# A change to a kernel

A Trainium2 kernel in raw Bass. Each change is traced through the code before it is run; then its result is given, and at the end why.

## The inputs

From the reference program:

~~~python
kernel_name = 'mk_macaron_d1_jaxref_r8_c119d0'
~~~

The reference program's inputs, by name, type and shape:

~~~text
L0_attn_hidden_states: float32 [4, 512, 256]
L0_attn_wq_a: float32 [256, 64]
L0_attn_q_a_norm_w: float32 [64]
L0_attn_wq_b: float32 [64, 2048]
L0_attn_wkv_a: float32 [256, 128]
L0_attn_kv_a_norm_w: float32 [64]
L0_attn_wkv_b: float32 [64, 2048]
L0_attn_wo: float32 [1024, 256]
L0_ffn_gate_kernel: float32 [256, 8]
L0_ffn_w0_kernel: float32 [8, 256, 512]
L0_ffn_w1_kernel: float32 [8, 256, 512]
L0_ffn_wo_kernel: float32 [8, 512, 256]
~~~

## The kernel

This version passes the check below. Parts that the changes do not touch are left out, as marked.

~~~python
import math
from contextlib import ExitStack
import numpy as np
import concourse.bass as bass
from concourse import mybir
F32 = mybir.dt.float32
F32R = mybir.dt.float32r
I32 = mybir.dt.int32
U32 = mybir.dt.uint32
ALU = mybir.AluOpType
ACT = mybir.ActivationFunctionType
AX = mybir.AxisListType
P = 128
B, S, D = 4, 512, 256
T = B * S
# ... lines 16 to 20 left out
GN = 2
# ... lines 22 to 31 left out
NH, HD, ROPE = 16, 64, 64
HALF = ROPE // 2
PAIRS = NH // 2
SCALE = (HD + ROPE) ** -0.5
NPAIR = B * PAIRS
# ... lines 37 to 39 left out
F32R_SHARED = 8 * S + PT_WORDS + B * GT * HD + 4 * 3 * P
BY_ACT, BY_DVE = (2, 3, 6), (0, 1, 4, 5, 7)
# ... lines 42 to 86 left out
class Steps:
    def __init__(self, eng, sem):
        self.eng, self.sem, self.done = eng, sem, 0
    def step(self, ins):
        ins.then_inc(self.sem, 1)
        self.done += 1
    def settle(self):
        self.eng.wait_ge(self.sem, self.done)
def build(nc, x_in, wq_a, qn_w, wq_rope, wq_in, wkv_a, kvn_w, wk_in, wv_in, wo, gate, w0, w1, wout, const, ids_in, out):
    xs = nc.dram_tensor("rows_by_expert", [E * REGION + SPARE * P, ROW], F32, kind="Internal").ap()
    xd = nc.dram_tensor("x_after_moe", [T, D], F32, kind="Internal").ap()
    invd = nc.dram_tensor("inverse_sums", [NPAIR, 2 * S], F32, kind="Internal").ap()
    atd = nc.dram_tensor("attended_transposed", [B * PAIRS * P, S], F32, kind="Internal").ap()
    ctx = ExitStack()
    with ctx:
        def sb(name, shape, dt=F32):
            return ctx.enter_context(nc.sbuf_tensor(name, shape, dt))
        def sem(name):
            return ctx.enter_context(nc.semaphore(name))
        def sems(name, n):
            return [sem(f"{name}{k}") for k in range(n)]
# ... lines 108 to 121 left out
        wpair = sb("query_weights", [P, PAIRS, 3, P])
        rows.append(wpair[:, :, :, :].rearrange("p a s n -> p (a s n)")[:, 0:GT * TOPK * ROW]
                    .rearrange("p (t k n) -> p t k n", t=GT, k=TOPK))
        wvo = sb("value_out_weights", [P, PAIRS, D])
# ... lines 126 to 207 left out
        rope_w = area(o, [PAIRS, 2, ROPE])
# ... lines 209 to 218 left out
        kEh, kOh, cq = (split_area(whi, k * B * S, [B, S]) for k in range(3))
        kEl, kOl = (split_area(wlo, k * B * S, [B, S]) for k in range(2))
        prob = [area(k * S, [S]) for k in range(4)]
        ropeA, ropeB, rope = (area((4 + k) * S, [S]) for k in range(3))
        raw, inv, att = ([area((7 + 2 * n + k) * S, [S]) for k in range(2)] for n in range(3))
        invT = area(13 * S, [P], 8)
        o = 0
        qh, ql = ([[split_area(split, o + (4 * k + 2 * par + hh) * S, [S]) for hh in range(2)] for par in range(2)]
                  for k in range(2))
        o += 8 * S
        pT = area(F32_SHARED + o, [10, GT, P])
        o += PT_WORDS
        values = area(F32_SHARED + o, [B, GT, HD])
        o += B * GT * HD
        wch, wcl = ([split_area(split, o + (2 * k + par) * 3 * P, [3, P]) for par in range(2)] for k in range(2))
        xTh, xTl = (split_area(parts, k * 3 * D, [3, KC, P]) for k in range(2))
        interTh, interTl = (split_area(parts, 6 * D + k * MLP, [MC, P]) for k in range(2))
        late = wraw[:, :, :].rearrange("p a n -> p (a n)")
        xprep = [late[:, u * GT * D:(u + 1) * GT * D].rearrange("p (a n) -> p a n", a=GT) for u in range(2)]
        m = 2 * GT * D
        xnT = late[:, m:m + KC * S].rearrange("p (c n) -> p c n", c=KC)
        psq = late[:, m:m + GT * 3 * HD].rearrange("p (t a n) -> p t a n", t=GT, a=3)
        m += KC * S
        proj, keys = (late[:, m + k * GT * 3 * HD:m + (k + 1) * GT * 3 * HD].rearrange("p (t n) -> p t n", t=GT) for k in range(2))
        m += 2 * GT * 3 * HD
        cqn = late[:, m:m + GT * P].rearrange("p (t n) -> p t n", t=GT)
        m += GT * P
        rt = [late[:, m + k * GT * HALF:m + (k + 1) * GT * HALF].rearrange("p (t n) -> p t n", t=GT) for k in range(4)]
        attl = [late[:, 0:PAIRS * S].rearrange("p (a n) -> p a n", a=PAIRS), area(F32_SHARED, [PAIRS, S])]
        x2group = [wlo_plain[:, 2 * B * S + k * GT * D:2 * B * S + (k + 1) * GT * D].rearrange("p (a n) -> p a n", a=GT)
                   for k in range(2)]
        xTr = [wvo[:, 0:KC * S // D, :].rearrange("p a n -> p (a n)").rearrange("p (c n) -> p c n", c=KC),
               area(F32_SHARED + PAIRS * S, [KC, S])]
        const_in, x_in_sem = sem("const_in"), sems("x_group_in", NG)
        attw_in, xd_copied = sem("attw_in"), sem("xd_copied")
        zrow_ready = sem("zrow_ready")
        own_v, own_a, own_p = sem("own_v"), sem("own_a"), sem("own_p")
        veps_ready, rstd_ready = sems("veps_ready", 3), sems("rstd_ready", 3)
        xn_ready, xn_psum = sems("xn_ready", 3), sems("xn_psum", 3)
        xn_sb0, xn_sb1 = sems("xn_sb_a", 3), sems("xn_sb_b", 3)
        xn_copied = sems("xn_copied", 2)
        logits_psum, diff_ready, e2_ready = sems("logits_psum", 2), sems("diff_ready", 2), sems("e2_ready", 2)
        mask_ready, ranks_psum = sems("mask_ready", 2), sems("ranks_psum", 2)
        slots_ready = sems("slots_ready", 2)
        scattered = [sems("scattered0_", 1), sems("scattered1_", 3)]
        x_rest_in = sem("x_rest_in")
        carry_ready, counts_psum, tables_ready, tails_zeroed = sems("carry_ready", 2), sems("counts_psum", 2), sems("tables_ready", 2), sems("tails_zeroed", 2)
        slots_in = [sems(f"slots_in{f}_", 3) for f in range(2)]
        w_in, whi_ready, wlo_ready = sems("expert_in", 2), sems("expert_high", 2), sems("expert_low", 2)
        outer_low_ready = sems("expert_outer_low", 2)
        xth_sb, ith_sb = sems("xt_high_sb", 2), sems("it_high_sb", 2)
        xt_psum, xt_sb = sems("xt_psum", 2), sems("xt_sb", 2)
        h0_psum, h1_psum = sems("h0_psum", 2), sems("h1_psum", 2)
        silu_ready, inter_ready = sems("silu_ready", 2), sems("inter_ready", 2)
        it_psum, it_sb = sems("it_psum", 2), sems("it_sb", 2)
        y_psum, y_sb = sems("y_psum", 2), sems("y_sb", 2)
        tag_sb = sems("tag_sb", 2)
        pool_issue = sem("pool_issue")
        added = [sems(f"added{f}_", 3) for f in range(2)]
        scaled_w, fold_psum = sem("scaled_w"), sem("fold_psum")
        folded_w, folded_v, wa_ready = sem("folded_w"), sem("folded_v"), sem("wa_ready")
        proj_psum, proj_sb, var2_ready, rms_ready = sem("proj_psum"), sem("proj_sb"), sem("var2_ready"), sem("rms_ready")
        keys_ready, kT_psum = sem("keys_ready"), sem("kT_psum")
        k_high, k_low, v_kept = sem("keys_high"), sem("keys_low"), sem("values_kept")
        wc_high, wcur_ready = (sem(f"query_weights_{k}") for k in ("high", "ready"))
        qa_psum, qb_psum, qz_psum = sem("qa_psum"), sem("qb_psum"), sem("qz_psum")
        turned_sb = sem("queries_turned")
        ropeA_sb, ropeB_sb, rope_ready = sem("ropeA_sb"), sem("ropeB_sb"), sem("rope_ready")
# ... lines 287 to 292 stand in the diff
        att_ready, att_stored = sem("att_ready"), sems("att_stored", 2)
        attl_in = sems("attl_in", 2)
        wo_psum, x2_ready, out_stored = sem("wo_psum"), sem("x2_ready"), sems("out_stored", 2)
        block = ctx.enter_context(nc.Block())
        def expert_steps(eng, step):
            step(0, 0)
            for k in (1, 2, 3):
                step(0, k)
            with eng.Fori(1, TILES // 3 - 1) as i:
                for k in (1, 2, 3):
                    step(i, k)
            for k in (1, 2):
                step(TILES // 3 - 1, k)
        def among(p, *these):
            return isinstance(p, int) and p in these
        def group_rows(f, g):
            t, n = GROUPS[f][g]
            return rows0[:, t:t + n, :, :] if f == 0 else rows[g % 3][:, 0:n, :, :]
        def group_slots(f, g):
            return slot[f][g if f == 0 else g % 3]
        def tile(k):
# ... lines 314 to 319 stand in the diff
            if k in BY_ACT:
                eng.wait_ge(pT_by_act, p * len(BY_ACT) + BY_ACT.index(k) + 1)
            else:
                eng.wait_ge(pT_by_dve, p * len(BY_DVE) + BY_DVE.index(k) + 1)
        def is_first(i, k):
            return isinstance(i, int) and (i, k) == (0, 0)
        def is_last(i, k):
            return isinstance(i, int) and 3 * i + k == TILES - 1
        @block.sync
        def _(sp):
            first = x_in[0].rearrange("(t p) d -> p t d", p=P)
            sp.dma_start(cst[:, 0:C_KCOS], const[:, 0:C_KCOS]).then_inc(const_in, 16)
            sp.dma_start(xall[:, 0:GN, :], first[:, 0:GN, :]).then_inc(x_in_sem[0], 16)
            sp.dma_start(ids[:, :], ids_in).then_inc(const_in, 16)
            sp.dma_start(gate_sb[:, :, :], gate.rearrange("(c p) e -> p c e", p=P)).then_inc(const_in, 16)
            sp.dma_start(xall[:, GN:GT, :], first[:, GN:GT, :]).then_inc(x_rest_in, 16)
            for g in range(1, NG):
                sp.dma_start(xall[:, g * GT:(g + 1) * GT, :],
                             x_in[g].rearrange("(t p) d -> p t d", p=P)).then_inc(x_in_sem[g], 16)
            def load_tables():
                sp.dma_start(cst[:, C_KCOS:C_ALL], const[:, C_KCOS:C_ALL]).then_inc(attw_in, 16)
                sp.dma_start(wproj[:, :, 0:2 * HD], wkv_a.rearrange("(c p) n -> p c n", p=P)).then_inc(attw_in, 16)
                sp.dma_start(wproj[:, :, 2 * HD:3 * HD], wq_a.rearrange("(c p) n -> p c n", p=P)).then_inc(attw_in, 16)
                for k in range(2):
                    rows_ = slice(k * HD, (k + 1) * HD)
                    sp.dma_start(norm_w[rows_, 0:1], qn_w.rearrange("(p a) -> p a", a=1)).then_inc(attw_in, 16)
                    sp.dma_start(norm_w[rows_, 1:2], kvn_w.rearrange("(p a) -> p a", a=1)).then_inc(attw_in, 16)
                sp.dma_start(kvn_row[:, :], kvn_w.rearrange("(a n) -> a n", a=1).to_broadcast([HD, HD])).then_inc(attw_in, 16)
            def load_head_weights():
                for k in range(2):
                    sp.dma_start(rope_w[k * HD:(k + 1) * HD].rearrange("p a h n -> p (a h n)"), wq_rope).then_inc(attw_in, 16)
                for to, w in ((qnT, wq_in), (knT, wk_in), (vT, wv_in)):
                    sp.dma_start(to.rearrange("p h n -> p (h n)"), w).then_inc(attw_in, 16)
            def load_output_weights():
                sp.dma_start(stage_o, wo.rearrange("(h v) n -> v h n", v=HD)).then_inc(attw_in, 16)
            def load_expert(f, e):
                to = wraw[:, bass.ds(e % 2, 1), :].rearrange("p a n -> p (a n)")
                for at, w, chunks, n in ((0, w0, KC, MLP), (KC * MLP, w1, KC, MLP), (2 * KC * MLP, wout, MC, D)):
                    sp.dma_start(to[:, at:at + chunks * n].rearrange("p (c n) -> p c n", c=chunks),
                                 w[bass.ds(e, 1)].rearrange("a (c p) n -> p (a c) n", p=P)).then_inc(w_in[f], 16)
            load_expert(0, 0)
            load_expert(0, 1)
            sp.dma_start(xd, x_in.rearrange("b s d -> (b s) d")).then_inc(xd_copied, 16)
            load_tables()
            load_output_weights()
            sp.wait_ge(zrow_ready, 2)
            for k in range(SPARE):
                at = E * REGION + k * P
                sp.dma_start(xs[at:at + P, :], zrow[:, :]).then_inc(tails_zeroed[0], 16)
            def moe(f):
                sp.wait_ge(tables_ready[f], 1)
                if f == 0:
                    for e in range(E // 2):
                        n = sp.value_load(cnt_i[0:1, e:e + 1], min_val=0, max_val=T)
                        sp.dma_start(xs[bass.ds(n + e * REGION, P), :], zrow[:, :]).then_inc(tails_zeroed[0], 16)
                    sp.wait_ge(tails_zeroed[0], 16 * (E + SPARE))
                    sp.wait_ge(scattered[0][0], 16 * NT * TOPK)
                else:
                    for u in range(3):
                        sp.wait_ge(scattered[1][u], 16 * GN * TOPK * ((NT // GN + 2 - u) // 3))
                sp.wait_ge(tables_ready[f], 2)
                def load_rows(t, v, again):
                    at = sp.value_load(row_tab[0:1, bass.ds(t, 1)], min_val=0, max_val=E * REGION + (SPARE - 1) * P)
                    if again:
                        sp.wait_ge(tag_sb[f], t - 2)
                    sp.dma_start(xslot[v], xs[bass.ds(at, P), :]).then_inc(slots_in[f][v], 16)
                load_rows(0, 0, False)
                load_rows(1, 1, False)
# ... lines 388 to 435 left out
            for p in range(NPAIR - 4):
# ... lines 437 to 439 left out
                if p % 4 == 0 and p > 0:
                    empty_rows(NPAIR - 4 + p // 4 - 1)
# ... lines 442 to 447 left out
            def load_attended(g):
                if g > 1:
                    sp.wait_ge(wo_psum, (g - 1) * GT)
                for v in range(2):
                    sp.wait_ge(att_stored[v], 16 * (g + 1) * PAIRS // 2)
                sp.dma_start(attl[g % 2], atd[g * PAIRS * P:(g + 1) * PAIRS * P, :]
# ... lines 454 to 457 left out
            for p in (NPAIR - 4, NPAIR - 3):
                store(p, p % 2)
                spread(p + 2, p % 2)
            sp.wait_ge(o_psum, NPAIR)
            load_attended(1)
            for p in (NPAIR - 2, NPAIR - 1):
# ... lines 464 to 478 left out
        def _(pool):
# ... lines 480 to 532 left out
            def load_weights(p, par):
                parts_ = slice(0, 3) if among(p, 0, 1) else slice(0, 3, 2)
                src = wpair[:, p % PAIRS, parts_, :]
# ... lines 536 to 556 left out
            def multiply(p, par):
# ... lines 558 to 560 left out
                pool.wait_ge(raw_sb, p + 1)
# ... lines 562 to 565 left out
            def root_first(half):
                pool.wait_ge(veps_ready[1], half + 1)
                root(1, 2 * half, 2)
# ... lines 569 to 597 left out
            def keep_values(g):
                pool.wait_ge(keys_ready, g + 1)
                nc.gpsimd.tensor_copy(values[:, g, :, :], keys[:, :, HD:2 * HD]).then_inc(v_kept, 1)
# ... lines 601 to 614 left out
            def pair(p, par):
                b, j = p // PAIRS + 1, p % PAIRS
# ... lines 617 to 620 left out
                if p + 3 < NPAIR:
                    load_weights(p + 3, 1 - par)
                if p + 1 < NPAIR:
                    rope_lower(p + 1, 1 - par)
                if b < B and j == 0 and b > 1:
                    root_rows(b)
                    norm_tiles(b)
                if b < B and j == 3:
                    root_latents(b)
                    turn_keys(b)
                if b < B and j == 4:
                    scale_keys(b)
                    keep_values(b)
                if p + 2 < NPAIR:
                    rope_sum(p + 2)
            for p in range(NPAIR):
                pair(p, p % 2)
            multiply(NPAIR - 2, 0)
            multiply(NPAIR - 1, 1)
# ... lines 640 to 653 left out
        def _(act):
# ... lines 655 to 697 left out
                def step(i, k):
                    t = i * 3 + k
                    if is_first(i, k):
                        xt_high(0, 0)
                    else:
                        e = act.value_load(split_tab[0:1, bass.ds(t, 1)], min_val=0, max_val=E - 1)
                        it_high(t - 1)
                    act.wait_ge(h0_psum[f], t + 1)
                    nc.scalar.activation(gated, bank[4][:, :], ACT.Silu).then_inc(silu_ready[f], 1)
                    if not is_last(i, k):
                        xt_high(t + 1, (k + 1) % 3)
                    if not is_first(i, k):
                        with act.If(e > 0):
                            act.wait_ge(w_in[f], e * 48 + 48)
                            split_high(f, e, 0)
                            split_high(f, e, 1)
                            act.wait_ge(y_psum[f], t)
                            split_high(f, e, 2)
                act.wait_ge(tables_ready[f], 2)
                expert_steps(act, step)
                it_high(TILES - 1)
            moe(0)
            def rows_out(g, c, b):
                act.wait_ge(xn_psum[1], g * 2 + c + 1)
                if c == 0 and g > 0:
                    act.wait_ge(var2_ready, g)
                nc.scalar.copy(xnT[:, c, :], bank[b][:, :]).then_inc((xn_sb0, xn_sb1)[c][1], 1)
            def latents_out(g, half, b):
                act.wait_ge(proj_psum, g * 2 + half + 1)
                act.wait_ge(keys_ready, g)
                nc.scalar.copy(proj[:, 2 * half:2 * half + 2, :].rearrange("p t n -> p (t n)"), bank[b][:, 0:6 * HD]).then_inc(proj_sb, 1)
            def squares(g):
                act.wait_ge(proj_sb, g * 2 + 2)
                nc.scalar.activation(psq[:, :, 0:3:2, :], proj.rearrange("p t (a n) -> p t a n", a=3)[:, :, 0:3:2, :],
                                     ACT.Square).then_inc(squares_sb, 1)
            def high_keys(g, n, b):
                act.wait_ge(kT_psum, g * 3 + n + 1)
                nc.scalar.copy((kEh, cq, kOh)[n][:, g, :], bank[b][:, :]).then_inc(k_high, 1)
            act.wait_ge(attw_in, 16 * 14)
            act.wait_ge(scaled_w, 1)
            for k in range(2):
                act.wait_ge(fold_psum, k + 1)
                src = bank[4 + k][:, :].rearrange("p (a h n) -> p a h n", a=4, h=2)
                for hh in range(2):
                    last = nc.scalar.activation(wpair[:, 4 * k:4 * k + 4, 2, (1 - hh) * HD:(2 - hh) * HD], src[:, :, hh, :],
                                                ACT.Copy, scale=norm_w[:, 0:1])
                last.then_inc(folded_w, 1)
            def value_weights(k, b):
                act.wait_ge(fold_psum, 2 + k + 1)
                nc.scalar.activation(wvo[:, 2 * k:2 * k + 2, :].rearrange("p a n -> p (a n)"), bank[b][:, :],
                                     ACT.Copy, scale=norm_w[:, 1:2]).then_inc(folded_v, 1)
            rows_out(0, 0, 0)
            for half in range(2):
                latents_out(0, half, 2 + half)
            squares(0)
            for k, b in enumerate(VALUE_BANKS):
                value_weights(k, b)
            for n, b in ((0, 4), (1, 6), (2, 5)):
                high_keys(0, n, b)
            def exp(s, k, par, first):
                hh, qt = tile(k % 8)
                act.wait_ge(max_ready, s + 1)
                if not first:
                    act.wait_ge(pT_psum, s - 3)
                nc.scalar.activation(prob[k % 4], bank[k % 4][:, :], ACT.Exp,
                                     bias=negmax[:, k % 8:k % 8 + 1],
                                     accum_out=psum[par][:, hh * GT + qt:hh * GT + qt + 1]).then_inc(exp_ready, 1)
# ... lines 765 to 771 stand in the diff
                act.wait_ge(qz_psum, p + 1)
                rows_ = (slice(HD, P), slice(0, HD))[hh]
                nc.scalar.copy(qh[par][hh][rows_], query_bank(p, 2)[rows_, :]).then_inc(qz_high, 1)
            def queries_turned(p):
                act.wait_ge(ropeA_sb, p + 1)
                act.wait_ge(rope_ready, p)
                for a in range(4):
                    b = a + 1 - 2 * (a % 2)
                    last = nc.scalar.copy(ropeB[a * HALF:(a + 1) * HALF], bank[7][b * HALF:(b + 1) * HALF, :])
                last.then_inc(turned_sb, 1)
            def queries_rope(p, par, hh):
                act.wait_ge(rope_ready, p + 1)
                rows_ = (slice(0, HD), slice(HD, P))[hh]
                nc.scalar.copy(qh[par][hh][rows_], rope[rows_]).then_inc(rope_high, 1)
            def take_inverse(p):
                act.wait_ge(invT_psum, p + 1)
                act.wait_ge(inv_stored, p * 16)
                nc.scalar.copy(invT, bank[7][0:8, 0:P]).then_inc(invT_sb, 1)
            def pair(p, par):
                first, last = p == 0, p == NPAIR - 1
                b, j = p // PAIRS + 1, p % PAIRS
                for k in range(8):
                    s = p * 8 + k
                    if b < B and k == 4:
                        if j == 1:
                            rows_out(b, 0, 6)
                        elif j == 2:
                            latents_out(b, 0, 6)
                        elif j == 5:
                            high_keys(b, 0, 6)
                        elif j == 6:
                            high_keys(b, 2, 6)
                    if not (last and k > 5):
                        exp(s + 2, k + 2, par if k < 6 else 1 - par, first and k < 2)
                    if b < B and k == 7:
                        if j == 1:
                            rows_out(b, 1, 6)
                        elif j == 2:
                            latents_out(b, 1, 6)
                            squares(b)
                        elif j == 5:
                            high_keys(b, 1, 6)
                    if k == (5 if first else 4) and p + 2 < NPAIR:
                        queries_turned(p + 2)
                    if k in BY_ACT:
                        copy_pT(p, par, k)
                    if k == (3 if first else 0) and not last:
                        for hh in range(2):
                            queries_latent(p + 1, 1 - par, hh)
                    if k == (4 if first else 1) and not last:
                        for hh in range(2):
                            queries_rope(p + 1, 1 - par, hh)
                    if k == 2 and not first:
                        take_inverse(p - 1)
            for hh in range(2):
                queries_latent(0, 0, hh)
            for hh in range(2):
                queries_rope(0, 0, hh)
            exp(0, 0, 0, True)
            exp(1, 1, 0, True)
            for p in range(NPAIR):
                pair(p, p % 2)
            take_inverse(NPAIR - 1)
            for g in range(NT // GN):
                last = g == NT // GN - 1
                if last:
                    act.wait_ge(w_in[1], 48 * 2)
                    split_high(1, 0, 0)
# ... lines 840 to 849 left out
        def _(dve):
# ... lines 851 to 1106 left out
            def sum_keys(g):
                own.settle()
                dve.wait_ge(v_kept, g)
# ... lines 1110 to 1128 left out
            def prepare(b, j, k):
                if (j, k) == (0, 3) and b > 1:
                    row_variance(b)
                elif (j, k) == (3, 3):
                    latent_variance(b)
                elif (j, k) == (5, 5):
                    lower_keys(b, 0, 6)
                elif (j, k) == (5, 7):
                    lower_keys(b, 1, 6)
                elif (j, k) == (6, 5):
                    lower_keys(b, 2, 6)
                elif (j, k) == (7, 3) and b + 1 < B:
                    row_stats(b + 1, (0, 1))
                elif (j, k) == (7, 6) and b + 1 < B:
                    row_stats(b + 1, (2, 3))
            def first_rows(half):
                tiles = (2 * half, 2 * half + 1)
                dve.wait_ge(x_in_sem[2 * half], 32)
                for j in tiles:
                    own.step(V.bn_stats(stats[:, j, :], xprep[0][:, j, :]))
                own.settle()
                for j in tiles:
                    own.step(V.bn_aggr(mv[:, j:j + 1, :].rearrange("p a b -> p (a b)"), stats[:, j, :]))
                own.settle()
                V.tensor_scalar(veps[:, 2 * half:2 * half + 2],
                                mv[:, 2 * half:2 * half + 2, 1:2].rearrange("p a b -> p (a b)"),
                                LN_EPS, None, ALU.add).then_inc(veps_ready[1], 1)
            for half in range(2):
                first_rows(half)
            for half in range(2):
                norm_tiles(0, (2 * half, 2 * half + 1))
            dve.wait_ge(xn_psum[1], 2)
            V.tensor_copy(xnT[:, 1, :], bank[1][:, :]).then_inc(xn_sb1[1], 1)
            row_stats(1, range(GT))
            row_variance(1)
            latent_variance(0)
            for n in range(4):
                turn_keys(n)
            sum_keys(0)
            scale_latents(0)
            scale_values(0)
            for n, b in ((0, 4), (1, 6), (2, 5)):
                lower_keys(0, n, b)
            def row_max(s, k):
                dve.wait_ge(s_psum, s + 1)
                V.tensor_reduce(negmax[:, k % 8:k % 8 + 1], bank[k % 4][:, :], AX.X, ALU.max, negate=True).then_inc(max_ready, 1)
            def ropes(p, which):
                if which == 0:
                    dve.wait_ge(qa_psum, p + 1)
                    if not among(p, 0):
                        dve.wait_ge(rope_ready, p)
                    V.tensor_tensor(ropeA, query_bank(p, 0)[:, :], qcos, ALU.mult).then_inc(ropeA_sb, 1)
                else:
                    if among(p, 0, 1):
                        dve.wait_ge(qb_psum, p + 1)
                        turned = query_bank(p, 1)[:, :]
                    else:
                        dve.wait_ge(turned_sb, p - 1)
                        turned = ropeB
                    V.tensor_tensor(ropeB, turned, qsin, ALU.mult).then_inc(ropeB_sb, 1)
            def latent_lower(p, par, hh):
                rows_ = (slice(HD, P), slice(0, HD))[hh]
                dve.wait_ge(qz_high, p * 2 + 1 + hh)
                V.tensor_tensor(ql[par][hh][rows_], query_bank(p, 2)[rows_, :], qh[par][hh][rows_].bitcast(F32),
                                ALU.subtract).then_inc(qz_low, 1)
            def take_output(p, par):
                dve.wait_ge(o_psum, p + 1)
                if not among(p, 0, 1):
                    dve.wait_ge(att_ready, p - 1)
                V.tensor_copy(raw[par], bank[6][:, :]).then_inc(raw_sb, 1)
# ... lines 1199 to 1205 stand in the diff
                              bank[4 + k % 2][:, :].rearrange("p (c n) -> p c n", c=GT)).then_inc(pT_by_dve, 1)
            def invert_sums(p, par):
                dve.wait_ge(exp_ready, p * 8 + 8)
                V.reciprocal(pinv[par], psum[par]).then_inc(pinv_ready, 1)
            def pair(p, par):
                first, last = p == 0, p == NPAIR - 1
# ... lines 1212 to 1231 stand in the diff
            ropes(0, 1)
            norm_tiles(1, range(GT))
            dve.wait_ge(v_kept, 1)
            latent_lower(0, 0, 0)
            latent_lower(0, 0, 1)
            dve.wait_ge(rope_high, 2)
            V.tensor_tensor(ql[0][1][HD:P], rope[HD:P], qh[0][1][HD:P].bitcast(F32), ALU.subtract).then_inc(rope_low, 1)
            row_max(0, 0)
            row_max(1, 1)
            row_max(2, 2)
            for p in range(NPAIR):
                pair(p, p % 2)
            invert_sums(NPAIR - 1, 1)
            take_output(NPAIR - 1, 1)
            own.step(V.tensor_scalar(carry, iota_e, 0.0, None, ALU.mult))
            own.settle()
            half = GN
            for t in range(NT):
                h, first = t // half, t % half == 0
                x = x2group[t // GT % 2]
                if t % GT == 0:
                    dve.wait_ge(x_in_sem[t // GT % 2], (t // GT // 2 + 4) * 16)
                dve.wait_ge(wo_psum, t + 1)
                j = t % GT
                V.tensor_tensor(x[:, j, :], x[:, j, :], bank[5 + j % 2][:, 0:D], ALU.add).then_inc(x2_ready, 1)
                if first:
                    if h > 1:
                        find_slots(1, h - 2)
                    if h > 0:
                        xt_out(2, h - 1, xTr[1])
                else:
                    dve.wait_ge(x2_ready, t + 1)
                    dve.wait_ge(xn_ready[2], h)
                    ln_stats(x[:, j - 1:j + 1, :], 0, half, veps_ready[2])
                    if h > 0:
                        choose(1, h - 1)
                    dve.wait_ge(rstd_ready[2], h + 1)
                    norm_rows(h, x[:, j - 1:j + 1, :])
            end = NT // half - 1
            split_low(1, 0, 0)
            xt_out(2, end, xTr[1])
            find_slots(1, end - 1)
            split_low(1, 0, 1)
            choose(1, end)
            split_low(1, 0, 2)
            find_slots(1, end)
            tables(1)
            moe(1)
        @block.tensor
        def _(pe):
            mm, tr = nc.tensor.matmul, nc.tensor.transpose
            def xn_transpose(n, g):
                pe.wait_ge(xn_ready[n], g + 1)
                for c, freed in ((0, xn_sb0[n]), (1, xn_sb1[n])):
                    pe.wait_ge(freed, g)
                    for j in range(GROUPS[n // 2][g][1]):
                        last = tr(bank[c][:, j * P:(j + 1) * P], group_rows(n // 2, g)[:, j, 0, c * P:(c + 1) * P], ident)
                    last.then_inc(xn_psum[n], 1)
            def logits(f, g):
                pe.wait_ge(xn_sb0[2 * f], g + 1)
                pe.wait_ge(xn_sb1[2 * f], g + 1)
                for j in range(GROUPS[f][g][1]):
                    for c in range(KC):
                        last = mm(bank[2][:, j * E:(j + 1) * E], xTr[f][:, c, j * P:(j + 1) * P], gate_sb[:, c, :],
                                  start=(c == 0), stop=(c == KC - 1))
                last.then_inc(logits_psum[f], 1)
            def ranks(f, g):
# ... lines 1299 to 1313 left out
            def moe(f):
# ... lines 1315 to 1370 left out
                def three(i, first):
# ... lines 1372 to 1374 left out
                    if not first:
# ... lines 1376 to 1433 left out
            def turn_first():
                for half in range(2):
                    pe.wait_ge(xn_ready[1], half + 1)
                    for c in range(KC):
                        for j in (2 * half, 2 * half + 1):
                            last = tr(bank[c][:, j * P:(j + 1) * P], xprep[0][:, j, c * P:(c + 1) * P], ident)
                        if half == 1:
                            last.then_inc(xn_psum[1], 1)
            def project(g, half, b):
                pe.wait_ge(xn_sb0[1], g + 1)
                pe.wait_ge(xn_sb1[1], g + 1)
                for j in range(2):
                    for c in range(KC):
                        last = mm(bank[b][:, j * 3 * HD:(j + 1) * 3 * HD],
                                  xnT[:, c, (2 * half + j) * P:(2 * half + j + 1) * P], wproj[:, c, :], start=(c == 0), stop=(c == KC - 1))
                last.then_inc(proj_psum, 1)
            def turn_keys(g, n, b):
                pe.wait_ge(keys_ready, g + 1)
                for j in range(GT):
                    src = (keys[:, j, 0:P], cqn[:, j, :], keys[:, j, HD:HD + P])[n]
                    last = tr(bank[b][:, j * P:(j + 1) * P], src, ident)
                last.then_inc(kT_psum, 1)
            turn_first()
            for half in range(2):
                project(0, half, 2 + half)
            for k, b in enumerate(VALUE_BANKS):
                if k == 3:
                    pe.wait_ge(folded_v, 1)
                fold_values(k, b)
            for n, b in ((0, 4), (1, 6), (2, 5)):
                turn_keys(0, n, b)
            def queries(p, par, part):
                src = cq[:, p // PAIRS, :]
                if part == 0:
                    pe.wait_ge(wcur_ready, p + 1)
                    if p % PAIRS == 0:
                        pe.wait_ge(k_low, p // PAIRS * 3 + 2)
                    if not among(p, 0):
                        pe.wait_ge(qz_low, p * 2)
                    if not among(p, 0, 1, 2):
                        pe.wait_ge(invT_sb, p - 2)
                elif among(p, 1):
                    pe.wait_ge((ropeA_sb, ropeB_sb)[part - 1], p + 1)
                elif not among(p, 0):
                    pe.wait_ge(turned_sb, p - 1)
                to = query_bank(p, part)
                mm(to[:, :], wch[par][:, part, :], src, start=True, stop=False)
                mm(to[:, :], wcl[par][:, part, :], src, start=False, stop=True)\
                    .then_inc((qa_psum, qb_psum, qz_psum)[part], 1)
            def scores(p, par, k):
                hh, qt = tile(k)
                if k == 0:
                    pe.wait_ge(rope_low, p * 2 + 2)
                    pe.wait_ge(qz_low, p * 2 + 2)
                    if p % PAIRS == 0:
                        pe.wait_ge(k_low, p // PAIRS * 3 + 3)
                high, low = (t[:, p // PAIRS, :] for t in ((kEh, kOh)[hh], (kEl, kOl)[hh]))
                q_high, q_low = (t[par][hh][:, qt * P:(qt + 1) * P] for t in (qh, ql))
                mm(bank[k % 4][:, :], q_high, high, start=True, stop=False)
                mm(bank[k % 4][:, :], q_high, low, start=False, stop=False)
                mm(bank[k % 4][:, :], q_low, high, start=False, stop=True).then_inc(s_psum, 1)
            def transposed(p, k, first):
                s = p * 8 + k
                pe.wait_ge(exp_ready, s + 1)
                if k > 1:
                    wait_pT(pe, p, k - 2)
                elif not first:
                    wait_pT(pe, p - 1, k + 6)
                for c in range(GT):
                    last = tr(bank[4 + k % 2][:, c * P:(c + 1) * P], prob[k % 4][:, c * P:(c + 1) * P], ident)
                last.then_inc(pT_psum, 1)
            def bank_back(b, j, second):
                if b == B:
                    return
                if j == 1:
                    pe.wait_ge((xn_sb0, xn_sb1)[second][1], b + 1)
                elif j == 2:
                    pe.wait_ge(proj_sb, b * 2 + second + 1)
                elif j == 5:
# ... lines 1513 to 1531 stand in the diff
            def pair(p, par):
                first, last = p == 0, p == NPAIR - 1
                b, j = p // PAIRS + 1, p % PAIRS
                for k in range(8):
                    transposed(p, k, first)
                    if k + AHEAD < 8:
                        scores(p, par, k + AHEAD)
                    elif not last:
                        scores(p + 1, 1 - par, k + AHEAD - 8)
                    if k < 3 and first:
                        queries(1, 1, k)
# ... lines 1543 to 1549 stand in the diff
                        inverse_transpose(p - 1, 1 - par)
                    if k == (4 if first else 3) and p + 2 < NPAIR:
                        queries(p + 2, par, 0)
                    if k == 3 and b < B:
                        pe.wait_ge(raw_sb, p)
                        if j == 1:
                            turn_rows(b, 0, 6)
                        elif j == 2:
                            project(b, 0, 6)
                        elif j == 5:
                            turn_keys(b, 0, 6)
                        elif j == 6:
                            turn_keys(b, 2, 6)
                    if k == 6 and j in (1, 2, 5):
                        bank_back(b, j, 0)
                        if b < B and j == 1:
                            turn_rows(b, 1, 6)
                        elif b < B and j == 2:
                            project(b, 1, 6)
                        elif b < B:
                            turn_keys(b, 1, 6)
            pe.wait_ge(folded_v, len(VALUE_BANKS))
            for part in range(3):
                queries(0, 0, part)
            keep_busy(3, 1)
            scores(0, 0, 0)
            scores(0, 0, 1)
            scores(0, 0, 2)
            for p in range(NPAIR):
# ... lines 1579 to 1585 stand in the diff
                if j == 0:
                    pe.wait_ge(attl_in[g % 2], g // 2 * 16 + 16)
                if t == 1:
                    pe.wait_ge(raw_sb, NPAIR)
                pe.wait_ge(x2_ready, max(t - 1, 0))
                for a in range(PAIRS):
                    last = mm(bank[5 + j % 2][:, 0:D], attl[g % 2][:, a, j * P:(j + 1) * P], wvo[:, a, :],
                              start=(a == 0), stop=(a == PAIRS - 1))
                last.then_inc(wo_psum, 1)
                if t % half == 0:
                    if h > 1:
                        ranks(1, h - 2)
                    if h > 0:
                        xn_transpose(2, h - 1)
                elif h > 0:
                    logits(1, h - 1)
            end = NT // half - 1
            keep_busy(3, 4)
            xn_transpose(2, end)
            ranks(1, end - 1)
            logits(1, end)
            keep_busy(2, 4)
            ranks(1, end)
            counts(1)
            keep_busy(10, 4)
            moe(1)
def by_head(w):
    return w.reshape(HD, NH, 2, HD)
def inputs_in_order(a):
    wq, wkv = by_head(a["L0_attn_wq_b"]), by_head(a["L0_attn_wkv_b"])
    turned = lambda w: w.transpose(2, 1, 0).reshape(HD, NH * HD)
    return {"hidden_states": a["L0_attn_hidden_states"], "wq_a": a["L0_attn_wq_a"], "q_a_norm_w": a["L0_attn_q_a_norm_w"],
            "wq_rope": wq[:, :, 1, :].reshape(HD, NH * ROPE), "wq_turned": turned(wq[:, :, 0, :]),
            "wkv_a": a["L0_attn_wkv_a"], "kv_a_norm_w": a["L0_attn_kv_a_norm_w"],
            "wk_turned": turned(wkv[:, :, 0, :]), "wv_turned": turned(wkv[:, :, 1, :]), "attn_wo": a["L0_attn_wo"],
            "gate": a["L0_ffn_gate_kernel"], "w0": a["L0_ffn_w0_kernel"], "w1": a["L0_ffn_w1_kernel"], "wo": a["L0_ffn_wo_kernel"]}
def kernel(**inputs):
    import concourse.bacc as bacc
    from concourse.bass_utils import run_bass_kernel_spmd
    nc = bacc.Bacc("TRN2", target_bir_lowering=False, num_devices=1)
    const, ids = constants()
    arrays = {name: np.ascontiguousarray(a) for name, a in inputs_in_order(inputs).items()}
    arrays["const_tables"], arrays["token_ids_in"] = const, ids
    args = [nc.dram_tensor(n, a.shape, mybir.dt.from_np(a.dtype), kind="ExternalInput").ap() for n, a in arrays.items()]
    out = nc.dram_tensor("out", (B, S, D), F32, kind="ExternalOutput").ap()
    build(nc, *args, out)
    r = run_bass_kernel_spmd(nc, [arrays], core_ids=[0])
    return r.results[0]["out"]
~~~

## The check

Each version is built for the chip and then run in the instruction-level simulator with its race detector on. The run must end, and the outputs must be finite and agree with the reference within bounds. A version can fail by a data race, a semaphore race, a deadlock, NaN or inf, wrong values, a read of memory that it has not written, or a refusal by the build. The simulator fills memory that was never written with NaN and refuses most reads of bytes that still belong to an earlier tile. The race detector takes semaphore waits and drains, with what follows from them, as order. Queue order serves between TensorE's matmuls and transposes, except in the row-tile case below; on another engine it does not order a compute instruction's write after an earlier compute instruction's read, whatever the distance. It also counts as data races, when nothing orders them, two engines on one PSUM bank and 32-partition quadrant, reads included; two matmuls from different row tiles of one tiling mode into one bank and quadrant; and two Pool instructions in which different Q7 cores both read or both write the same 16 partitions, the cores being counted from each operand's start partition. A wait on an engine's compute instruction covers its earlier compute instructions. Most reads of SBUF or PSUM bytes last written under another tensor's name are refused, padding included.

## Change 1, to the kernel above

~~~diff
--- before.py
+++ after.py
@@ -287,6 +287,7 @@
         qz_high, qz_low, rope_high, rope_low = sem("qz_high"), sem("qz_low"), sem("rope_high"), sem("rope_low")
         s_psum, max_ready, exp_ready = sem("s_psum"), sem("max_ready"), sem("exp_ready")
         pT_psum, pT_by_act, pT_by_dve = sem("pT_psum"), sem("pT_by_act"), sem("pT_by_dve")
+        o_half = sem("o_first_half")
         o_psum, raw_sb, squares_sb = sem("o_psum"), sem("raw_sb"), sem("squares_sb")
         pinv_ready, invT_psum, invT_sb, inv_stored = sem("pinv_ready"), sem("invT_psum"), sem("invT_sb"), sem("inv_stored")
         inv_in = sems("inv_in", 2)
@@ -314,6 +315,8 @@
             return k % 2, k // 2
         def query_bank(p, part):
             return bank[(7, 6, 3)[part]] if among(p, 0) else bank[7]
+        def apart(p):
+            return p > 0 and (p // PAIRS + 1 == B or p % PAIRS in (0, 3, 4, 7))
         def pT_place(par, k):
             return k + 2 * par if k < 2 else k + 2
         def wait_pT(eng, p, k):
@@ -765,7 +768,7 @@
             def copy_pT(p, par, k):
                 act.wait_ge(pT_psum, p * 8 + k + 1)
                 if k == 2 and not among(p, 0):
-                    act.wait_ge(o_psum, p)
+                    act.wait_ge(o_half, p)
                 nc.scalar.copy(pT[:, pT_place(par, k), :, :],
                                bank[4 + k % 2][:, :].rearrange("p (c n) -> p c n", c=GT)).then_inc(pT_by_act, 1)
             def queries_latent(p, par, hh):
@@ -1199,7 +1202,7 @@
             def copy_pT(p, par, k):
                 dve.wait_ge(pT_psum, p * 8 + k + 1)
                 if k == 0 and not among(p, 0, 1):
-                    dve.wait_ge(o_psum, p - 1)
+                    dve.wait_ge(o_half, p - 1)
                 if k == 4 and not among(p, 0):
                     dve.wait_ge(o_psum, p)
                 V.tensor_copy(pT[:, pT_place(par, k), :, :],
@@ -1212,20 +1215,24 @@
                 for k in range(8):
                     if first and k in (1, 2):
                         ropes(1, k - 1)
+                    if k == (6 if apart(p) else 2) and not first:
+                        take_output(p - 1, 1 - par)
                     if k == 2 and not first:
-                        take_output(p - 1, 1 - par)
                         invert_sums(p - 1, 1 - par)
                     if k == (5 if first else 4) and not among(p, NPAIR - 2, NPAIR - 1):
                         ropes(p + 2, 0)
                     if k == 0 and not first and not last:
                         ropes(p + 1, 1)
-                    if k in BY_DVE:
+                    late_copy = k == 4 and apart(p)
+                    if k in BY_DVE and not late_copy:
                         copy_pT(p, par, k)
                     if k == (4 if first else 1) and not last:
                         for hh in range(2):
                             latent_lower(p + 1, 1 - par, hh)
                     if not (last and k + AHEAD > 7):
                         row_max(p * 8 + k + AHEAD, k + AHEAD)
+                    if late_copy:
+                        copy_pT(p, par, k)
                     if p // PAIRS + 1 < B:
                         prepare(p // PAIRS + 1, p % PAIRS, k)
             ropes(0, 0)
@@ -1513,19 +1520,20 @@
                     pe.wait_ge(k_low, b * 3 + second + 1)
                 elif j == 6:
                     pe.wait_ge(k_low, b * 3 + 3)
-            def attend(p, par):
-                pe.wait_ge(v_kept, p // PAIRS + 1)
-                pe.wait_ge(raw_sb, p)
-                bank_back(p // PAIRS + 1, p % PAIRS, 1)
+            def attend(p, par, halves):
+                if 0 in halves:
+                    pe.wait_ge(v_kept, p // PAIRS + 1)
+                    pe.wait_ge(raw_sb, p)
+                    bank_back(p // PAIRS + 1, p % PAIRS, 1)
                 wait_pT(pe, p, BY_ACT[-1])
                 wait_pT(pe, p, BY_DVE[-1])
-                for half in range(2):
+                for half in halves:
                     for c in range(GT):
                         for hh in range(2):
                             a, b = (pT_place(par, half * 4 + n * 2 + hh) for n in range(2))
                             last = mm(bank[6][hh * HD:(hh + 1) * HD, half * 2 * P:(half + 1) * 2 * P].rearrange("p (t n) -> p t n", t=2),
                                       values[:, p // PAIRS, c, :], pT[:, a:b + 1:b - a, c, :], start=(c == 0), stop=(c == GT - 1))
-                last.then_inc(o_psum, 1)
+                    last.then_inc((o_half, o_psum)[half], 1)
             def inverse_transpose(p, par):
                 pe.wait_ge(pinv_ready, p + 1)
                 tr(bank[7][0:8, 0:P], pinv[par], ident).then_inc(invT_psum, 1)
@@ -1543,7 +1551,9 @@
                     if k == 0 and not first and not last:
                         queries(p + 1, 1 - par, 2)
                     if k == 1 and not first:
-                        attend(p - 1, 1 - par)
+                        attend(p - 1, 1 - par, (0,) if apart(p) else (0, 1))
+                    if k == 4 and apart(p):
+                        attend(p - 1, 1 - par, (1,))
                     if k == 2 and not first:
                         if not last:
                             pe.wait_ge(qz_low, p * 2 + 4)
@@ -1579,7 +1589,7 @@
                 pair(p, p % 2)
             pe.wait_ge(invT_sb, NPAIR - 1)
             inverse_transpose(NPAIR - 1, 1)
-            attend(NPAIR - 1, 1)
+            attend(NPAIR - 1, 1, (0, 1))
             half = GN
             for t in range(NT):
                 g, j, h = t // GT, t % GT, t // half
~~~

### Trace

1. The hunks, in order.
 - Hunk 1 adds semaphore `o_half`.
 - Hunk 2 adds `apart(p)`: p > 0 and either the last batch or p % 8 in (0, 3, 4, 7).
 - Hunk 3 makes the ScalarE `copy_pT` at k == 2 wait on `o_half` >= p instead of `o_psum` >= p.
 - Hunk 4 makes the VectorE `copy_pT` at k == 0 wait on `o_half` >= p-1. The k == 4 wait on `o_psum` >= p stays.
 - Hunk 5 moves `take_output(p - 1, ...)` (bank 6 into `raw`) on VectorE from k == 2 to k == 6 when `apart(p)`, and puts the k == 4 copy after `row_max`.
 - Hunk 6 gives `attend` a `halves` argument. Half 0 increments `o_half` and half 1 increments `o_psum`. The `v_kept`, `raw_sb` and `bank_back` waits stay with half 0.
 - Hunk 7 leaves TensorE issuing half 0 at k == 1 and, when `apart(p)`, issues half 1 at k == 4.
 - Hunk 8 passes (0, 1) to the final `attend`.

2. Semaphore counts. Each pair increments `o_half` once and `o_psum` once, whether the halves are split or joined. After `attend(q)` both read q+1. Waiters ask for `o_half` >= p and >= p-1, and `o_psum` >= p, p+1 and, on SP, NPAIR. The counts are consistent and only TensorE increments either one. The total number of semaphores cannot be formed from the printed lines; growth is one.

3. Which `pT` places each half reads. `pT_place` gives k+2*par for k < 2 and k+2 otherwise, so the places are 0..9. Half 0 reads tiles 0..3: places 0, 1 (or 2, 3) and 4, 5. Half 1 reads tiles 4..7: places 6..9. The ScalarE copies of k = 2 and 3 write places 4 and 5, which half 0 of pair p-1 read, and `o_half` >= p closes that. The VectorE copies of k = 0 and 1 write the places of the same parity, last read by half 0 of pair p-2, and `o_half` >= p-1 closes those.

4. Does the ScalarE copy of k = 6 (place 8) still follow half 1 of pair p-1, now that its `o_psum` wait is gone? It waits on `pT_psum` >= p*8+7, incremented by the last transpose of `transposed(p, 6)`. TensorE issues that after half 1, at k == 1 or k == 4. The Trainium skill's TensorE page says that matmuls start and end in program order, so the wait covers half 1. This closes.

5. The VectorE copies of k = 4, 5 and 7 write places 6, 7 and 9. The first waits on `o_psum` >= p and the others come after it on the same engine with that wait behind them. The moved `row_max(p*8 + 7, ...)` now comes before that k = 4 copy, assuming AHEAD = 3 as the three scores issued up front indicate. TensorE issues `scores(p, par, 7)` at k = 4 ahead of the second half, so that order forms no cycle by itself.

6. Bank 6 and the accumulation flags. Half 0 writes columns 0..255 and half 1 columns 256..511, each with its own start and stop. Half 0 is finished before half 1 starts, so clearing the written-bits at half 1's start leaves half 0's data in place. Between them TensorE issues only the work of k = 1..4. The turns and projections into bank 6 occur for j in 1, 2, 5, 6, and `apart` excludes those j while b < B. No other writer enters bank 6 between the halves.

7. Every waiter on `raw_sb` now has to be checked, since `take_output` moved. `take_output(q)` waits on `o_psum` >= q+1 and is the printed increment of `raw_sb`, bringing it to q+1. The waiters are:
 - `attend(p-1)` half 0, on `raw_sb` >= p-1;
 - Pool's `multiply`, on `raw_sb` >= p+1;
 - the output stage, on `raw_sb` >= NPAIR;
 - TensorE's pair loop: `if k == 3 and b < B:` followed by `pe.wait_ge(raw_sb, p)`.
 The last stands before the tests on j, so it runs for every j of the first three batches, not only for those that use bank 6. The diff leaves it alone.

8. First trips by hand. p = 0: `apart` is false and the wait is `raw_sb` >= 0, which passes. p = 1 and p = 2 (j = 1, 2, b = 1): `apart` is false. TensorE issues both halves of `attend(p-1)` at k = 1, VectorE runs `take_output(p-1)` at k = 2, and `raw_sb` reaches p. The k = 3 wait passes, as in the earlier version.

9. p = 3: b = 1, j = 3, so `apart(3)` is true and b < B. At k = 1 TensorE issues `attend(2, 0, (0,))`, whose wait is `raw_sb` >= 2, met by `take_output(1)` during p = 2. `o_half` becomes 3; `o_psum` stays at 2. At k = 3 TensorE reaches `pe.wait_ge(raw_sb, 3)`. `raw_sb` is 2, and its third increment is `take_output(2)`.

10. Where is `take_output(2)`? On VectorE at p = 3 it now stands at k == 6, with `dve.wait_ge(o_psum, 3)`. The third increment of `o_psum` comes from half 1 of `attend(2)`, which TensorE issues at `if k == 4 and apart(p)`, behind the k = 3 wait in its own queue. VectorE stops even earlier: the copy of k = 4 waits for `pT_psum` >= 29, from `transposed(3, 4)`, also behind that wait, and `row_max` of tile 31 waits for scores issued at k = 4.

11. Could anything else release it? The final `take_output(NPAIR - 1, 1)` lies after the pair loop. Other increments of `raw_sb` would have to be in left-out lines, but the passing code's waits (`multiply` at p+1, the output stage at NPAIR = 32) match exactly one per pair. The cycle is therefore TensorE k = 3 wait -> `take_output(2)` -> `o_psum` 3 -> TensorE k = 4. It does not depend on timing.

12. Other places, briefly. For b == B the k = 3 wait is skipped, so the last batch alone would not close this cycle. p = 4, 7, 8 and their like in the first three batches would repeat it. Before p = 3 the changed waits are closed by steps 3 to 5, so no race is expected ahead of the stop.

13. Weighing. The regions of `pT` and bank 6 look well ordered, and no new operand form appears. The certain fault is the unconditional `raw_sb` wait at k = 3 on a pair whose second half is issued at k = 4. The forecast is a deadlock at the fourth pair, in TensorE and VectorE together, with the other engines stopping behind them.

Verdict before the run: it deadlocks (chance of passing: 3 in 100).

### Result

The version deadlocked.

~~~text
DeadlockException: Deadlock detected!
simulate(): machine quiescent with 7 timeline(s) still parked — deadlock:
  Core 0: PE waits for DVE, DVE waits for PE.
  The program has branches, so an instruction said to be still to come may never run.
  Core 0: PE is stuck at I-14444 (EventSemaphore, just before kernel.py:1510): raw_sb (Sem238) is 2 and must be >= 3. DVE I-10221 (TensorCopy, kernel.py:1201) would add 1, but comes 6 instructions after I-10211, where DVE is stuck; 29 more instructions would add to it.
  Core 0: DVE is stuck at I-10211 (TensorReduce, kernel.py:1177): s_psum (Sem230) is 31 and must be >= 32. PE I-14451 (Matmult, kernel.py:1501) would add 1, but comes 7 instructions after I-14444, where PE is stuck; 224 more instructions would add to it.
  Core 0: SP is stuck at I-785 (DMACopy, kernel.py:427): invT_sb (Sem242) is 3 and must be >= 4. ACT I-7119 (TensorCopy, kernel.py:792) would add 1, but comes 20 instructions after I-7087, where ACT is stuck; 28 more instructions would add to it.
  Core 0: ACT is stuck at I-7087 (EventSemaphore, just before kernel.py:765): max_ready (Sem231) is 31 and must be >= 32. DVE I-10211 (TensorReduce, kernel.py:1177) would add 1, but DVE is stuck at it; 224 more instructions would add to it.
  Core 0: PL is stuck at I-3732 (TensorTensor, kernel.py:550): ropeB_sb (Sem224) is 5 and must be >= 6. DVE I-10229 (TensorTensor, kernel.py:1191) would add 1, but comes 10 instructions after I-10211, where DVE is stuck; 26 more instructions would add to it.
~~~

## Trying a fix

Steps 9 to 11 found it: PE at I-14444 wants `raw_sb` 3, supplied by DVE I-10221, `take_output(2)`; DVE I-10211 wants `s_psum` 32 from PE I-14451. The k == 3 wait must apply only where bank 6 is borrowed, never when `apart(p)`.

~~~diff
--- before.py
+++ after.py
@@ -1561,5 +1561,5 @@
                     if k == (4 if first else 3) and p + 2 < NPAIR:
                         queries(p + 2, par, 0)
-                    if k == 3 and b < B:
+                    if k == 3 and b < B and not apart(p):
                         pe.wait_ge(raw_sb, p)
                         if j == 1:
~~~

Split pairs no longer wait at k == 3 for an output whose second half follows at k == 4. Pairs with j in 1, 2, 5, 6 keep the wait before borrowing bank 6. Half 0 still waits for the previous `take_output`, so bank 6 stays ordered, and no count changes. The remaining risk is a later deadlock or race through left-out lines; the likely order of `multiply` and `store` there leaves enough slack. Chance of passing: 88 in 100.

The patched version passed the check.

The run confirms that the k == 3 wait was the fault and that nothing behind it fails this check; the patched version was not run on a chip. The patch cures it, keeping the whole change and dropping only a wait that guards no bank 6 work in split pairs. The order of `multiply` and `store` that the try assumed was a guess at left-out lines.

## Why change 1 failed

The rule comes from the code: a wait must not stand in an engine's queue ahead of the instruction that its count depends on. Before the change both halves were issued at k == 1, ahead of the k == 3 wait, and `take_output` ran at k == 2, so the wait could be met for every j. In split pairs, half 0 of the next `attend` still keeps bank 6 in order through `raw_sb`. The same waits would hang a chip (not run).

The trace in hindsight. The forecast was right, and by the real cause. Step 7 decided it by noting that the `raw_sb` wait stands before the tests on j; steps 9 and 10 followed it to p = 3, with numbers that recount correctly. Steps 5 and 11 leaned on left-out lines, AHEAD = 3 and the absence of other `raw_sb` increments; the message agrees with both, since DVE is parked on the 32nd score in that pair and the increments of `raw_sb` that it counts, 2 made, the DVE copy and 29 more, come to NPAIR = 32. The pass of the patched version shows that the check finds no fault in the regions of steps 3 to 6 behind the deadlock.

To carry over. When a consumer or part of its producer moves to a later step of a software pipeline, list every wait in the producer's own queue on what the consumer signals, directly or through other engines, and see whether one now stands ahead of work that the consumer's queue must wait for first, including waits placed outside the condition for the work they protect.
